# A change to a kernel

A Trainium2 kernel in raw Bass. Each change is traced through the code before it is run; then its result is given, and at the end why.

## The inputs

From the reference program:

~~~python
kernel_name = 'mk_xattn_ffn_d2_seqx_r8_e258b0'
~~~

The reference program's inputs, by name, type and shape:

~~~text
x: float32 [4, 256, 256]
ctx_1024: float32 [4, 256, 128]
fside_BxS2xS2_0: float32 [4, 256, 256]
L0_xattn_Wq: float32 [128, 128]
L0_xattn_bq: float32 [128]
L0_xattn_Wk: float32 [128, 128]
L0_xattn_bk: float32 [128]
L0_ffn_w_fc: float32 [1024, 256]
L0_ffn_w_proj: float32 [256, 1024]
L1_ffn_Wq: float32 [256, 512]
L1_ffn_keys: float32 [4, 128, 2, 64]
L1_ffn_e_down: float32 [2048, 256]
L1_ffn_e_up: float32 [2048, 256]
~~~

## The kernel

This version passes the check below. Parts that the changes do not touch are left out, as marked.

~~~python
from contextlib import ExitStack
import concourse.bass as bass
import numpy as np
from concourse import mybir
ALU = mybir.AluOpType
ACT = mybir.ActivationFunctionType
F32 = mybir.dt.float32
F32R = mybir.dt.float32r
BF16 = mybir.dt.bfloat16
U32 = mybir.dt.uint32
AX = mybir.AxisListType
P = 128
MAGIC = 12582912.0
LN_EPS = 1e-5
SQ_EPS = 1e-6
SQ_MAX = 127.0
# ... lines 17 to 24 left out
def build(nc, x, ctx_1024, fside, wq0, bq0, wk0, bk0, w_fc, w_proj, wq1, keys, e_down, e_up, out):
    B, S, D = x.shape
    C = ctx_1024.shape[2]
    HID = w_fc.shape[0]
    H, NK, _, DK = keys.shape
    E = e_down.shape[0]
    K = 8
    NT = B * S // P
    TPB = S // P
    EROWS = E // NK
    NS = len(SHRINKS)
    CH = 1024
    NBLK = CH // TB_BLOCK
    NCH = 2 * HID * D // P // CH
    NU = NCH * NS
    ctx = ExitStack()
    with ctx:
        def sb(name, shape, dt=F32):
            return ctx.enter_context(nc.sbuf_tensor(name, shape, dt))
        def sem(name):
            return ctx.enter_context(nc.semaphore(name))
        X = sb("X", [P, NT, D])
        CTX = sb("CTX", [P, NT, C])
        GUW = sb("GUW", [P, NT, D])
        ctxT = sb("ctxT", [P, B * S])
        XN = sb("XN", [P, NT, D])
# ... lines 51 to 56 left out
        ident = sb("ident", [P, P])
        identb = sb("identb", [P, P], BF16)
        nidentr = sb("nidentr", [P, P], F32R)
        ones = sb("ones", [P, P])
        magic_bf = sb("magic_bf", [P, 1])
        nmagic = sb("nmagic", [P, 1])
# ... lines 63 to 72 left out
        ARENA = 33 * 1024
        arena = sb("arena", [P, ARENA])
        def cut(at, n, dt=F32):
            v = arena[:, at:at + n]
            return v if dt == F32 else v.bitcast(dt)
        KI = 1024
        W = cut(0, 4 * KI)
        W1T = cut(4 * KI, 2 * KI).rearrange("p (k o) -> p k o", k=2)
        W2T = cut(6 * KI, 2 * KI).rearrange("p (k o) -> p k o", k=HID // P)
        h2T = cut(8 * KI, 8 * KI).rearrange("p (k t) -> p k t", k=HID // P)
# ... lines 83 to 91 left out
        KY = cut(28 * KI, 512).rearrange("p (h c) -> p h c", h=H)
# ... lines 93 to 95 left out
        errm = cut(30 * KI + 512, NBLK * NS).rearrange("p (b j) -> p b j", b=NBLK)
        qs = cut(30 * KI + 768, 10 * NBLK).rearrange("p (s b) -> p s b", s=10)
# ... lines 98 to 117 stand in the diff
        iotaI = cut(13 * KI, 2 * KI, BF16).rearrange("p (j g) -> p j g", g=32)
        oh = cut(15 * KI, 2 * KI, BF16).rearrange("p (j g) -> p j g", g=32)
        msk = cut(17 * KI, 1 * KI, BF16).rearrange("p (j g) -> p j g", g=32)
        wc = cut(18 * KI, 3 * KI, BF16).rearrange("p (c j g) -> p c j g", c=3, g=32)
        xT4 = cut(21 * KI, 1 * KI).rearrange("p (s k t) -> p s k t", s=2, k=2)
        qT4 = cut(22 * KI, 2 * KI).rearrange("p (s h t) -> p s h t", s=2, h=H)
# ... lines 124 to 128 left out
        m_xs = sb("m_xs", [P, B, 2])
        sm = sb("sm", [P, B, 2, 2])
        tmpa = sb("tmpa", [P, B, 2])
        tmpb = sb("tmpb", [P, B, 2])
        rsc = sb("rsc", [P, B, 4])
        rin = sb("rin", [P, B, 4])
        m_a = sb("m_a", [P, B])
        sm2 = sb("sm2", [P, B, 2])
        t2a = sb("t2a", [P, B])
        t2b = sb("t2b", [P, B])
        rsc2 = sb("rsc2", [P, B, 4])
# ... lines 140 to 146 left out
        fin = sb("fin", [P, H, K])
        pk = sb("pk", [P, H, K], U32)
        pab = sb("pab", [P, 2, H, K], U32)
        pabf = sb("pabf", [P, 2, H, K])
        isel = sb("isel", [P, 2, H, K])
        hi = sb("hi", [P, H, K])
# ... lines 153 to 159 stand in the diff
            return bank[i][:, :].rearrange("p (a n) -> p a n", a=2)
        ld = {n: sem("ld_" + n) for n in ("x", "ctx", "guw", "w0", "b0", "wfc", "wproj", "wq1", "keys", "ed", "eu")}
        s_const = sem("s_const")
# ... lines 163 to 177 stand in the diff
        def _(sp):
            sp.dma_start(CTX[:, :, :], ctx_1024.rearrange("b (n p) c -> p (b n) c", p=P)).then_inc(ld["ctx"], 16)
# ... lines 180 to 183 left out
            sp.dma_start(X[:, :, :], x.rearrange("b (n p) d -> p (b n) d", p=P)).then_inc(ld["x"], 16)
# ... lines 185 to 187 left out
            sp.dma_start(GUW[:, :, :], fside.rearrange("b (n p) d -> p (b n) d", p=P)).then_inc(ld["guw"], 16)
# ... lines 189 to 201 left out
        def _(pool):
            n = [0]
            def link(ins):
                n[0] += 1
                ins.then_inc(s_pool, 1)
                pool.wait_ge(s_pool, n[0])
# ... lines 208 to 225 left out
            def square_hidden(i):
                m, half = i // 2, i % 2
                pool.wait_ge(s["f1_e"], i + 1)
                pool.tensor_tensor(h2T[:, m, half * 512:half * 512 + 512], hr[:, i % 2, :], hr[:, i % 2, :],
                                   ALU.mult).then_inc(s["hsq"], 1)
# ... lines 231 to 235 left out
            for g in range(NU):
                pool.wait_ge(s["squared"], g + 1)
# ... lines 238 to 240 left out
                pool.tensor_tensor(qf[:, g % 2], sq[:, :, 0:32], sq[:, :, 32:64], ALU.add).then_inc(s["folded"], 1)
                if g % NS == 8 and g // NS + 1 < NCH:
                    split(g // NS + 1)
                if 27 <= g < 35:
# ... lines 245 to 255 stand in the diff
                for k in range(2):
                    for n in range(2):
                        last = pe.transpose(dst[:, k, n * P:n * P + P], src[:, n, k * P:k * P + P], idn)
                return last
            pe.wait_ge(s_const, 1)
# ... lines 261 to 375 left out
                if 41 <= g < 49:
                    ffn1(g - 33)
# ... lines 378 to 453 stand in the diff
                    if i:
                        pe.wait_ge(s["d_q_e"], 2 * b + 1)
# ... lines 456 to 460 left out
                    last.then_inc(s["d_q_t"], 1)
            def sims(b, n):
                t = 2 * b + n
                pe.wait_ge(s["d_q_e"], 2 * b + 2)
                if t:
                    pe.wait_ge(s["d_simread"], t)
# ... lines 467 to 471 left out
                last.then_inc(s["d_sim_t"], 1)
            def experts(b, lo, hi_):
                for i in range(lo, hi_):
                    g = 8 * b + i
                    if g >= 2:
                        pe.wait_ge(s["d_g_e"], g - 1)
                    for r in range(2):
                        for k in range(2):
                            at = (2 * i + r) * P
                            last = pe.matmul(bk2(4 + i % 2)[:, r, :], EDT[:, k, at:at + P], xT4[:, b % 2, k, :],
                                             start=(k == 0), stop=(k == 1))
                    last.then_inc(s["d_g_t"], 1)
# ... lines 484 to 489 stand in the diff
                        pe.wait_ge(s["d_c_e"], u - 1)
                    for g8 in range(8):
                        g = 8 * q + g8
                        for c in range(3):
# ... lines 494 to 526 stand in the diff
            for i in range(2):
                act.wait_ge(s["ctxT_t"], i + 1)
                act.copy(ctxT[:, i * 512:i * 512 + 512], bank[1 + i][:, :]).then_inc(s["ctxT_e"], 1)
            act.wait_ge(s["w0T_t"], 1)
            act.copy(W0[:, 2:4, :], bank[0][:, 0:2 * P].rearrange("p (w c) -> p w c", w=2)).then_inc(s["w0T_e"], 1)
            act.wait_ge(s["keyT_t"], 1)
            act.copy(keysT[:, :, :], bank[3].rearrange("p (h c) -> p h c", h=H)).then_inc(s["keyT_e"], 1)
            act.wait_ge(ld["b0"], 32)
            for w in range(2):
                for half in range(2):
                    act.wait_ge(s["qk_t"], 2 * w + half + 1)
                    act.activation(qkT[:, w, half * 512:half * 512 + 512], bank[2 * w + half], ACT.Identity,
                                   bias=(bq, bk)[w][:, 0:1]).then_inc(s["qk_e"], 1)
            def std(b, n, name):
                act.wait_ge(s[name + "_var"], b + 1)
                act.activation(rstd[:, n * b:n * b + n], mv[:, n * b:n * b + n, 1], ACT.Sqrt,
                               bias=lneps[:, 0:1]).then_inc(s[name + "_std"], 1)
# ... lines 544 to 590 left out
            for g in range(NU):
# ... lines 592 to 615 left out
                    relu(g - 26)
# ... lines 617 to 659 stand in the diff
                for i in range(2):
                    act.wait_ge(s["d_q_t"], 2 * b + i + 1)
                    act.copy(qT4[:, b % 2, 2 * i:2 * i + 2, :], bk2(6)).then_inc(s["d_q_e"], 1)
            def gate(b, lo, hi_):
                for i in range(lo, hi_):
                    g = 8 * b + i
                    act.wait_ge(s["d_g_t"], g + 1)
# ... lines 667 to 678 stand in the diff
            def link(ins):
                n[0] += 1
                ins.then_inc(s_dve, 1)
                dve.wait_ge(s_dve, n[0])
            def ln_stats(b, nt, name):
                for t in range(nt * b, nt * b + nt):
                    ins = dve.bn_stats(stats[:, t, :], X[:, t, :])
                link(ins)
                for t in range(nt * b, nt * b + nt):
                    ins = dve.bn_aggr(mv[:, t, :], stats[:, t, :])
                ins.then_inc(s[name + "_var"], 1)
            def ln_apply(b, nt, name):
                if nt == NT:
                    dve.wait_ge(s[name + "_std"], 1)
                else:
                    dve.wait_ge(s[name + "_std"], b + 1)
                link(dve.reciprocal(rstd[:, nt * b:nt * b + nt], rstd[:, nt * b:nt * b + nt]))
                for t in range(nt * b, nt * b + nt):
                    ins = dve.tensor_scalar(XN[:, t, :], X[:, t, :], mv[:, t, 0:1], rstd[:, t:t + 1],
                                            ALU.subtract, ALU.mult)
                    if nt == NT and t % 2:
                        ins.then_inc(s[name], 1)
                if nt != NT:
                    ins.then_inc(s[name], 1)
# ... lines 703 to 764 left out
            for g in range(NU):
# ... lines 766 to 777 left out
                if g == 5:
                    dve.wait_ge(s["ctxT_e"], 2)
                    dve.tensor_reduce(m_w2[:, :], ctxT[:, :].rearrange("p (b t) -> p b t", b=B), AX.X, ALU.max,
                                      apply_absolute_value=True)
                if g == 9:
                    for b in range(B):
                        dve.wait_ge(s["attn_t"], b + 1)
                        xb = X[:, 2 * b:2 * b + 2, :]
# ... lines 786 to 789 left out
                if g == 12:
# ... lines 791 to 795 left out
                    for b in range(B):
                        ln_apply(b, 2, "ln2")
# ... lines 798 to 800 left out
                    quantise(g // NS - 1)
# ... lines 802 to 906 stand in the diff
                        ins = dve.max(s12[:, h, a, :], bank[a][:, h * NK:h * NK + NK])
                link(ins)
                for h in range(H):
# ... lines 910 to 915 stand in the diff
                for h in range(H):
                    ins = dve.max(fin[:, h, :], flat[:, h, :])
                link(ins)
                for h in range(H):
                    ins = dve.max_index(pk[:, h, :], fin[:, h, :], flat[:, h, :])
                dve.tensor_scalar(coef[:, :, :], fin[:, :, :], 0.0, None, ALU.max)
# ... lines 922 to 927 stand in the diff
                i8 = iota8[:, 0, :].unsqueeze(1).to_broadcast([P, H * K, K])
                for a in range(2):
                    e3 = eqs.rearrange("p h k j -> p (h k) j")
                    sel = pabf[:, a].rearrange("p h k -> p (h k)").unsqueeze(2).to_broadcast([P, H * K, K])
                    link(dve.tensor_tensor(e3, i8, sel, ALU.is_equal))
# ... lines 933 to 935 left out
                pv = pack[:, :, :].rearrange("p f (h k) -> p f h k", h=H)
                link(dve.tensor_scalar(hi[:, :, :], isel[:, 0], float(EROWS), float(NK - 1), ALU.is_ge, ALU.mult))
                dve.tensor_tensor(pv[:, 1], isel[:, 1], hi[:, :, :], ALU.max)
                dve.tensor_scalar(pv[:, 0], isel[:, 0], float(EROWS - 1), slot16[:, 0:1], ALU.min, ALU.add)
                link(dve.tensor_copy(pv[:, 2], coef[:, :, :]))
# ... lines 941 to 955 stand in the diff
                b, i = t // 2, t % 2
                dve.wait_ge(s["d_g_e"], 8 * b + 8)
                if t >= 2:
                    dve.wait_ge(s["d_up_t"], t - 1)
                gv = G[:, b % 2, :, i * P:i * P + P].rearrange("p e (s g) -> p g s e", s=4)
                pv = PR[:, i, :, :].rearrange("p e (s g) -> p g s e", s=4)
                for q in range(4):
                    dve.wait_ge(s["d_c_t"], 4 * t + q + 1)
                    cv = bank[2 + q % 2][:, :].rearrange("p (g s e) -> p g s e", g=8, s=4)
                    dve.tensor_tensor(pv[:, 8 * q:8 * q + 8], cv, gv[:, 8 * q:8 * q + 8], ALU.mult
                                      ).then_inc(s["d_c_e"], 1)
            def result(t):
                dve.wait_ge(s["d_up_t"], t + 1)
# ... lines 969 to 979 stand in the diff
def kernel(**inputs):
# ... lines 981 to 994 left out
~~~

## The check

Each version is built for the chip and then run in the instruction-level simulator with its race detector on. The run must end, and the outputs must be finite and agree with the reference within bounds. A version can fail by a data race, a semaphore race, a deadlock, NaN or inf, wrong values, a read of memory that it has not written, or a refusal by the build. The simulator fills memory that was never written with NaN and refuses most reads of bytes that still belong to an earlier tile.

## Change 1, to the kernel above

~~~diff
--- before.py
+++ after.py
@@ -98,20 +98,23 @@
         qkT = cut(8 * KI, 2 * KI).rearrange("p (w t) -> p w t", w=2)
         att = cut(10 * KI, 2 * KI).rearrange("p (n m) -> p n m", n=NT)
         attT = cut(12 * KI, 2 * KI).rearrange("p (n m) -> p n m", n=NT)
-        xs = cut(0, 2 * KI).rearrange("p (n d) -> p n d", n=NT)
-        ws = cut(2 * KI, 2 * KI).rearrange("p (n d) -> p n d", n=NT)
-        xwq = cut(4 * KI, 2 * KI, BF16).rearrange("p (b w n d) -> p b w n d", b=B, w=2, n=2)
-        xwT = cut(6 * KI, 2 * KI, BF16).rearrange("p (b w k t) -> p b w k t", b=B, w=2, k=2)
-        hh = cut(8 * KI, 2 * KI).rearrange("p (n o) -> p n o", n=NT)
-        wsb = cut(10 * KI, 1 * KI).rearrange("p (b o) -> p b o", b=B)
-        sg = cut(11 * KI, 1 * KI).rearrange("p (n i) -> p n i", n=NT)
-        av = cut(12 * KI, 1 * KI).rearrange("p (n i) -> p n i", n=NT)
-        a2 = cut(13 * KI, 2 * KI).rearrange("p (b w n i) -> p b w n i", b=B, w=2, n=2)
-        a2q = cut(15 * KI, 1 * KI, BF16).rearrange("p (b w n i) -> p b w n i", b=B, w=2, n=2)
-        a2T = cut(16 * KI, 1 * KI, BF16).rearrange("p (b w t) -> p b w t", b=B, w=2)
-        dg = cut(18 * KI, 2 * KI).rearrange("p (b k r c) -> p b k r c", b=B, k=2, r=2)
-        dw = cut(20 * KI, 1 * KI).rearrange("p (b k c) -> p b k c", b=B, k=2)
-        yy = cut(22 * KI, 2 * KI).rearrange("p (n o) -> p n o", n=NT)
+        def cset(at, n, dt=F32):
+            return arena[:, 25 * KI:33 * KI].rearrange("p (s n) -> p s n", s=2)[:, :, at:at + n] if dt == F32 else \
+                arena[:, 25 * KI:33 * KI].bitcast(dt).rearrange("p (s n) -> p s n", s=2)[:, :, 2 * at:2 * at + 2 * n]
+        xs = cset(0, 512).rearrange("p s (n d) -> p s n d", n=2)
+        ws = cset(512, 512).rearrange("p s (n d) -> p s n d", n=2)
+        hh = xs
+        yy = ws
+        xwq = cset(1024, 512, BF16).rearrange("p s (w n d) -> p s w n d", w=2, n=2)
+        a2 = cset(1024, 512).rearrange("p s (w n i) -> p s w n i", w=2, n=2)
+        xwT = cset(1536, 512, BF16).rearrange("p s (w k t) -> p s w k t", w=2, k=2)
+        wsb = cset(2048, 256)
+        sg = cset(2304, 256).rearrange("p s (n i) -> p s n i", n=2)
+        av = cset(2560, 256).rearrange("p s (n i) -> p s n i", n=2)
+        a2q = cset(2816, 256, BF16).rearrange("p s (w n i) -> p s w n i", w=2, n=2)
+        a2T = cset(3072, 256, BF16).rearrange("p s (w t) -> p s w t", w=2)
+        dg = cset(3328, 512).rearrange("p s (k r c) -> p s k r c", k=2, r=2)
+        dw = cset(3840, 256).rearrange("p s (k c) -> p s k c", k=2)
         G = cut(0, 8 * KI).rearrange("p (s e t) -> p s e t", s=2, e=EROWS)
         PR = cut(8 * KI, 4 * KI).rearrange("p (s e t) -> p s e t", s=2, e=EROWS)
         iotaJ = cut(12 * KI, 1 * KI, BF16).rearrange("p (j g) -> p j g", g=32)
@@ -153,7 +156,7 @@
         coef = sb("coef", [P, H, K])
         cres = sb("cres", [P, H, K])
         pack = sb("pack", [P, 5, H * K], BF16)
-        packT = sb("packT", [P, 5, H * K], BF16)
+        packT = ctxT[:, 0:5 * H * K].bitcast(BF16).rearrange("p (s f k) -> p s f k", s=2, f=5)
         pair = [ctx.enter_context(nc.psum_tensor(f"pair{i}", [P, 1024], F32)) for i in range(4)]
         bank = [pair[i // 2][:, i % 2 * 512:i % 2 * 512 + 512] for i in range(8)]
         def bk2(i):
@@ -163,15 +166,18 @@
         s_pool = sem("s_pool")
         s_dve = sem("s_dve")
         s_act = sem("s_act")
+        F2_BANK = (4, 5, 2, 3)
         names = """w0T_t w0T_e ctxT_t ctxT_e keyT_t keyT_e qk_t qk_e energy_t negmax probs_exp probs xT_t xT_e
             attT_t attT_e attn_t x1 ln1_var ln1_std ln1 guwT_t guwT_e ln2_var ln2_std ln2 x2T_t x2T_e edT_t edT_e
             scaled absolute part1 part2 y_act y_dve clipped diff squared folded reduced wquant wT_t wT_e f1_t f1_e hsq f2_t x2
-            ln3_var ln3_std ln3 c_xT_t c_ratio c_root c_diag c_bc_t c_pre c_quant c_qT_t c_qT_e c_h_t c_wsb c_h
-            c_silu c_a c_aT_t c_ratio2 c_root2 c_diag2 c_bc2_t c_pre2 c_quant2 c_q2T_t c_q2T_e c_y_t c_wsb2 x3
-            ln4_var ln4_std ln4 d_xT_t d_xT_e d_q_t d_q_e d_sim_t d_simread d_g_t d_g_e d_onehot d_c_t d_c_e
+            ln3_var ln3_std ln3 c_xT_t c_ratio c_root c_diag c_bc_t c_pre c_quant c_qT_t c_qT_e c_ws_t c_h_t c_wsb c_h
+            c_silu c_a c_aT_t c_ratio2 c_root2 c_diag2 c_bc2_t c_pre2 c_quant2 c_q2T_t c_q2T_e c_ws2_t c_y_t c_wsb2 x3
+            ln4_var ln4_std ln4 d_xT_t d_xT_e d_q_t d_q_e d_sim_t d_simread d_g_t d_g_e d_packed d_mask d_onehot d_onehot_p d_c_t d_c_e
             d_up_t d_y stored0 stored1""".split()
         s = {n: sem("s_" + n) for n in names}
         block = ctx.enter_context(nc.Block())
+        def cbank(b):
+            return 7 if b == 1 else 6
         def on_act(g):
             return 0 < g < NU and g % 2 == 1
         @block.sync
@@ -245,11 +251,18 @@
                     square_hidden(g - 27)
                 if 43 <= g < 51:
                     square_hidden(g - 35)
-            pool.wait_ge(s["x3"], B)
+            pool.wait_ge(s["x2"], B)
             pool.iota(iotaJ, pattern=[[1, 64], [0, 32]], base=0, channel_multiplier=0,
                       allow_small_or_imprecise_dtypes=True)
             pool.iota(iotaI, pattern=[[1, P], [0, 32]], base=0, channel_multiplier=0,
                       allow_small_or_imprecise_dtypes=True).then_inc(s_const, 1)
+            pool.wait_ge(s_const, 2)
+            for t in range(NT):
+                pool.wait_ge(s["d_mask"], t + 1)
+                if t:
+                    pool.wait_ge(s["d_c_t"], 4 * t)
+                pool.tensor_tensor(wc[:, 2], msk, packT[:, t % 2, 4, :].unsqueeze(1).to_broadcast([P, 64, 32]),
+                                   ALU.mult).then_inc(s["d_onehot_p"], 1)
         @block.tensor
         def _(pe):
             def t4(dst, src, idn):
@@ -378,76 +391,79 @@
             w_transposed(NCH - 1)
             pe.wait_ge(s["wT_e"], 8)
             pe.wait_ge(s["hsq"], 16)
-            for b in range(B):
-                if b < 2:
-                    pe.wait_ge(s["squared"], NU - 1)
-                else:
-                    pe.wait_ge(s["squared"], NU)
+            def ffn2(b):
+                pe.wait_ge(s["squared"], NU)
                 for n in range(2):
                     at = b * S + n * P
                     for k in range(HID // P):
-                        last = pe.matmul(bk2(4 + b)[:, n, :], h2T[:, k, at:at + P], W2T[:, k, :],
+                        last = pe.matmul(bk2(F2_BANK[b])[:, n, :], h2T[:, k, at:at + P], W2T[:, k, :],
                                          start=(k == 0), stop=(k == HID // P - 1))
                 last.then_inc(s["f2_t"], 1)
-            for b in range(B):
+            def c_x_transposed(b):
                 pe.wait_ge(s["ln3"], b + 1)
-                t4(bk2(b), XN[:, 2 * b:2 * b + 2, :], ident[:, :]).then_inc(s["c_xT_t"], 1)
-            for b in range(B):
+                if b >= 2:
+                    pe.wait_ge(s["x3"], b - 1)
+                    pe.wait_ge(s["d_q_e"], 2 * (b - 2) + 4)
+                t4(bk2(cbank(b)), XN[:, 2 * b:2 * b + 2, :], ident[:, :]).then_inc(s["c_xT_t"], 1)
+            def c_factors(b):
                 pe.wait_ge(s["c_diag"], b + 1)
-                pe.wait_ge(s["x2"], b + 1)
                 for k in range(2):
                     for r in range(2):
-                        last = pe.matmul(bk2(4 + b)[:, r, k * P:k * P + P], ones[:, :], dg[:, b, k, r, :],
+                        last = pe.matmul(bk2(cbank(b))[:, r, k * P:k * P + P], ones[:, :], dg[:, b % 2, k, r, :],
                                          start=True, stop=True)
                 last.then_inc(s["c_bc_t"], 1)
-            for b in range(B):
+            def c_quantised_transposed(b):
                 pe.wait_ge(s["c_quant"], b + 1)
-                qv = bank[b][:, :].bitcast(BF16).rearrange("p (w k t) -> p w k t", w=2, k=2)
+                qv = bank[cbank(b)].bitcast(BF16).rearrange("p (w k t) -> p w k t", w=2, k=2)
                 for w in range(2):
-                    last = t4(qv[:, w], xwq[:, b, w], identb[:, :])
+                    last = t4(qv[:, w], xwq[:, b % 2, w], identb[:, :])
                 last.then_inc(s["c_qT_t"], 1)
-            for b in range(B):
+            def c_row_scales(b):
                 pe.wait_ge(s["c_qT_e"], b + 1)
+                for k in range(2):
+                    last = pe.matmul(bank[cbank(b)][:, k * P:k * P + P], ones[:, :], dw[:, b % 2, k, :],
+                                     start=True, stop=True)
+                last.then_inc(s["c_ws_t"], 1)
+            def c_first(b):
+                pe.wait_ge(s["c_wsb"], b + 1)
                 for n in range(2):
                     for k in range(2):
-                        pe.matmul(bk2(b)[:, n, :], xwT[:, b, 0, k, n * P:n * P + P], xwT[:, b, 1, k, :],
-                                  start=(k == 0), stop=(k == 1))
-                pe.wait_ge(s["c_pre"], b + 1)
-                for k in range(2):
-                    last = pe.matmul(bank[4 + b][:, k * P:k * P + P], ones[:, :], dw[:, b, k, :],
-                                     start=True, stop=True)
+                        last = pe.matmul(bk2(cbank(b))[:, n, :], xwT[:, b % 2, 0, k, n * P:n * P + P],
+                                         xwT[:, b % 2, 1, k, :], start=(k == 0), stop=(k == 1))
                 last.then_inc(s["c_h_t"], 1)
-            for b in range(B):
+            def c_a_transposed(b):
                 pe.wait_ge(s["c_a"], b + 1)
                 for n in range(2):
-                    last = pe.transpose(bank[b][:, n * P:n * P + P], av[:, 2 * b + n, :], ident[:, :])
+                    last = pe.transpose(bank[cbank(b)][:, n * P:n * P + P], av[:, b % 2, n, :], ident[:, :])
                 last.then_inc(s["c_aT_t"], 1)
-            for b in range(B):
+            def c_factors2(b):
                 pe.wait_ge(s["c_diag2"], b + 1)
                 for r in range(2):
-                    last = pe.matmul(bank[4 + b][:, r * P:r * P + P], ones[:, :], dg[:, b, 0, r, :],
+                    last = pe.matmul(bank[cbank(b)][:, r * P:r * P + P], ones[:, :], dg[:, b % 2, 0, r, :],
                                      start=True, stop=True)
                 last.then_inc(s["c_bc2_t"], 1)
-            for b in range(B):
+            def c_quantised2_transposed(b):
                 pe.wait_ge(s["c_quant2"], b + 1)
-                qv = bank[b][:, 0:256].bitcast(BF16).rearrange("p (w n t) -> p w n t", w=2, n=2)
+                qv = bank[cbank(b)][:, 0:256].bitcast(BF16).rearrange("p (w n t) -> p w n t", w=2, n=2)
                 for w in range(2):
                     for n in range(2):
-                        last = pe.transpose(qv[:, w, n, :], a2q[:, b, w, n, :], identb[:, :])
+                        last = pe.transpose(qv[:, w, n, :], a2q[:, b % 2, w, n, :], identb[:, :])
                 last.then_inc(s["c_q2T_t"], 1)
-            for b in range(B):
+            def c_row_scales2(b):
                 pe.wait_ge(s["c_q2T_e"], b + 1)
+                for k in range(2):
+                    last = pe.matmul(bank[cbank(b)][:, k * P:k * P + P], ones[:, :], dw[:, b % 2, k, :],
+                                     start=True, stop=True)
+                last.then_inc(s["c_ws2_t"], 1)
+            def c_second(b):
+                pe.wait_ge(s["c_wsb2"], b + 1)
                 for n in range(2):
-                    pe.matmul(bk2(b)[:, n, :], a2T[:, b, 0, n * P:n * P + P], a2T[:, b, 1, :], start=True, stop=True)
-                pe.wait_ge(s["c_pre2"], b + 1)
-                for k in range(2):
-                    last = pe.matmul(bank[4 + b][:, k * P:k * P + P], ones[:, :], dw[:, b, k, :],
+                    last = pe.matmul(bk2(cbank(b))[:, n, :], a2T[:, b % 2, 0, n * P:n * P + P], a2T[:, b % 2, 1, :],
                                      start=True, stop=True)
                 last.then_inc(s["c_y_t"], 1)
             def pre(b):
                 pe.wait_ge(s["ln4"], b + 1)
-                if b:
-                    pe.wait_ge(s["d_q_e"], 2 * b)
+                pe.wait_ge(s["x3"], max(b + 1, min(2, B)))
                 t4(bk2(6), XN[:, 2 * b:2 * b + 2, :], ident[:, :]).then_inc(s["d_xT_t"], 1)
                 pe.wait_ge(s["d_xT_e"], b + 1)
                 for i in range(2):
@@ -484,6 +500,7 @@
             def scatter(b, n):
                 t = 2 * b + n
                 pe.wait_ge(s["d_onehot"], t + 1)
+                pe.wait_ge(s["d_onehot_p"], t + 1)
                 for q in range(4):
                     u = 4 * t + q
                     if u >= 2:
@@ -494,33 +511,92 @@
                             last = pe.matmul(bank[2 + q % 2][:, g8 * 64:g8 * 64 + 64], oh[:, :, g], wc[:, c, :, g],
                                              start=(c == 0), stop=(c == 2))
                     last.then_inc(s["d_c_t"], 1)
-            def up(b, n):
+            def up(b, n, lo, hi_):
                 t = 2 * b + n
-                pe.wait_ge(s["d_c_e"], 4 * t + 4)
-                if t:
-                    pe.wait_ge(s["d_y"], t)
-                for e in range(EROWS):
+                if lo == 0:
+                    pe.wait_ge(s["d_c_e"], 4 * t + 4)
+                    if t:
+                        pe.wait_ge(s["d_y"], t)
+                    else:
+                        pe.wait_ge(s["x3"], 2)
+                for e in range(lo, hi_):
                     last = pe.matmul(bk2(7)[:, n, :], PR[:, n, e, :], EU[:, e, :], start=(e == 0),
                                      stop=(e == EROWS - 1))
-                last.then_inc(s["d_up_t"], 1)
+                if hi_ == EROWS:
+                    last.then_inc(s["d_up_t"], 1)
             pe.wait_ge(ld["wq1"], 16)
             pe.wait_ge(ld["eu"], 16)
-            pe.wait_ge(s["x3"], B)
+            ffn2(0)
+            ffn2(1)
+            c_x_transposed(0)
+            ffn2(2)
+            c_factors(0)
+            c_x_transposed(1)
+            ffn2(3)
+            c_quantised_transposed(0)
+            c_factors(1)
+            c_row_scales(0)
+            c_first(0)
+            c_quantised_transposed(1)
+            c_row_scales(1)
+            c_first(1)
+            c_a_transposed(0)
+            c_a_transposed(1)
+            c_factors2(0)
+            c_factors2(1)
+            c_quantised2_transposed(0)
+            c_quantised2_transposed(1)
+            c_row_scales2(0)
+            c_second(0)
+            c_row_scales2(1)
+            c_second(1)
             pre(0)
             sims(0, 0)
             experts(0, 0, 8)
             for b in range(B):
+                ahead, mlp = b + 1 < B, b + 2 < B
                 sims(b, 1)
                 scatter(b, 0)
-                up(b, 0)
-                if b + 1 < B:
+                if ahead:
                     pre(b + 1)
-                    experts(b + 1, 0, 4)
+                if mlp:
+                    c_x_transposed(b + 2)
+                up(b, 0, 0, EROWS // 2)
+                if mlp:
+                    c_factors(b + 2)
+                up(b, 0, EROWS // 2, EROWS)
+                if ahead:
+                    experts(b + 1, 0, 2)
+                if mlp:
+                    c_quantised_transposed(b + 2)
+                if ahead:
+                    experts(b + 1, 2, 3)
+                if mlp:
+                    c_row_scales(b + 2)
+                if ahead:
+                    experts(b + 1, 3, 4)
+                if mlp:
+                    c_first(b + 2)
                 scatter(b, 1)
-                if b + 1 < B:
+                if mlp:
+                    c_a_transposed(b + 2)
+                if ahead:
                     sims(b + 1, 0)
-                    experts(b + 1, 4, 8)
-                up(b, 1)
+                    experts(b + 1, 4, 6)
+                if mlp:
+                    c_factors2(b + 2)
+                if ahead:
+                    experts(b + 1, 6, 7)
+                if mlp:
+                    c_quantised2_transposed(b + 2)
+                if ahead:
+                    experts(b + 1, 7, 8)
+                if mlp:
+                    c_row_scales2(b + 2)
+                up(b, 1, 0, EROWS // 2)
+                if mlp:
+                    c_second(b + 2)
+                up(b, 1, EROWS // 2, EROWS)
         @block.scalar
         def _(act):
             act.wait_ge(s_const, 1)
@@ -617,43 +693,39 @@
                 if 42 <= g < 50:
                     relu(g - 34)
             weights_out(NCH - 1)
-            for b in range(B):
-                std(b, 2, "ln3")
-            for b in range(B):
+            def c_root(b):
                 act.wait_ge(s["c_ratio"], b + 1)
                 act.activation(sm[:, b, 1, :], tmpa[:, b, :], ACT.Sqrt).then_inc(s["c_root"], 1)
-            for b in range(B):
+            def c_integers(b):
                 act.wait_ge(s["c_pre"], b + 1)
-                act.activation(xwq[:, b, 0], xs[:, 2 * b:2 * b + 2, :], ACT.Identity, bias=nmagic[:, 0:1])
-                act.activation(xwq[:, b, 1], ws[:, 2 * b:2 * b + 2, :], ACT.Identity,
+                act.activation(xwq[:, b % 2, 0], xs[:, b % 2], ACT.Identity, bias=nmagic[:, 0:1])
+                act.activation(xwq[:, b % 2, 1], ws[:, b % 2], ACT.Identity,
                                bias=nmagic[:, 0:1]).then_inc(s["c_quant"], 1)
-            for b in range(B):
+            def c_integers_out(b):
                 act.wait_ge(s["c_qT_t"], b + 1)
-                act.copy(xwT[:, b].rearrange("p w k t -> p (w k t)"), bank[b][:, :].bitcast(BF16)
+                act.copy(xwT[:, b % 2].rearrange("p w k t -> p (w k t)"), bank[cbank(b)].bitcast(BF16)
                          ).then_inc(s["c_qT_e"], 1)
-            for b in range(B):
-                act.wait_ge(s["c_h_t"], b + 1)
-                act.copy(wsb[:, b, :], bank[4 + b][:, 0:256]).then_inc(s["c_wsb"], 1)
-            for b in range(B):
+            def c_row_scales_out(b):
+                act.wait_ge(s["c_ws_t"], b + 1)
+                act.copy(wsb[:, b % 2, :], bank[cbank(b)][:, 0:256]).then_inc(s["c_wsb"], 1)
+            def c_silu(b):
                 act.wait_ge(s["c_h"], b + 1)
-                act.activation(sg[:, 2 * b:2 * b + 2, :], hh[:, 2 * b:2 * b + 2, 0:C], ACT.Silu
-                               ).then_inc(s["c_silu"], 1)
-            for b in range(B):
+                act.activation(sg[:, b % 2], hh[:, b % 2, :, 0:C], ACT.Silu).then_inc(s["c_silu"], 1)
+            def c_root2(b):
                 act.wait_ge(s["c_ratio2"], b + 1)
                 act.activation(sm2[:, b, 1:2], t2a[:, b:b + 1], ACT.Sqrt).then_inc(s["c_root2"], 1)
-            for b in range(B):
+            def c_integers2(b):
                 act.wait_ge(s["c_pre2"], b + 1)
-                act.activation(a2q[:, b].rearrange("p w n i -> p (w n i)"), a2[:, b].rearrange("p w n i -> p (w n i)"),
+                act.activation(a2q[:, b % 2].rearrange("p w n i -> p (w n i)"),
+                               a2[:, b % 2].rearrange("p w n i -> p (w n i)"),
                                ACT.Identity, bias=nmagic[:, 0:1]).then_inc(s["c_quant2"], 1)
-            for b in range(B):
+            def c_integers2_out(b):
                 act.wait_ge(s["c_q2T_t"], b + 1)
-                act.copy(a2T[:, b].rearrange("p w t -> p (w t)"), bank[b][:, 0:256].bitcast(BF16)
+                act.copy(a2T[:, b % 2].rearrange("p w t -> p (w t)"), bank[cbank(b)][:, 0:256].bitcast(BF16)
                          ).then_inc(s["c_q2T_e"], 1)
-            for b in range(B):
-                act.wait_ge(s["c_y_t"], b + 1)
-                act.copy(wsb[:, b, :], bank[4 + b][:, 0:256]).then_inc(s["c_wsb2"], 1)
-            for b in range(B):
-                std(b, 2, "ln4")
+            def c_row_scales2_out(b):
+                act.wait_ge(s["c_ws2_t"], b + 1)
+                act.copy(wsb[:, b % 2, :], bank[cbank(b)][:, 0:256]).then_inc(s["c_wsb2"], 1)
             def queries(b):
                 act.wait_ge(s["d_xT_t"], b + 1)
                 act.copy(xT4[:, b % 2], bk2(6)).then_inc(s["d_xT_e"], 1)
@@ -667,12 +739,71 @@
                     if b >= 2:
                         act.wait_ge(s["d_c_e"], 8 * (b - 1))
                     act.activation(G[:, b % 2, 2 * i:2 * i + 2, :], bk2(4 + i % 2), ACT.Silu).then_inc(s["d_g_e"], 1)
-            act.wait_ge(s["x3"], B)
+            std(0, 2, "ln3")
+            std(1, 2, "ln3")
+            c_root(0)
+            std(2, 2, "ln3")
+            c_root(1)
+            std(3, 2, "ln3")
+            c_integers(0)
+            c_integers_out(0)
+            c_row_scales_out(0)
+            c_integers(1)
+            c_integers_out(1)
+            c_row_scales_out(1)
+            c_silu(0)
+            c_silu(1)
+            c_root2(0)
+            c_root2(1)
+            c_integers2(0)
+            c_integers2(1)
+            c_integers2_out(0)
+            c_row_scales2_out(0)
+            c_integers2_out(1)
+            c_row_scales2_out(1)
+            std(0, 2, "ln4")
+            std(1, 2, "ln4")
             queries(0)
             gate(0, 0, 8)
-            for b in range(1, B):
-                queries(b)
-                gate(b, 0, 8)
+            for b in range(B):
+                ahead, mlp = b + 1 < B, b + 2 < B
+                if ahead:
+                    queries(b + 1)
+                if mlp:
+                    c_root(b + 2)
+                if ahead:
+                    gate(b + 1, 0, 1)
+                if mlp:
+                    c_integers(b + 2)
+                if ahead:
+                    gate(b + 1, 1, 2)
+                if mlp:
+                    c_integers_out(b + 2)
+                if ahead:
+                    gate(b + 1, 2, 3)
+                if mlp:
+                    c_row_scales_out(b + 2)
+                if ahead:
+                    gate(b + 1, 3, 4)
+                if mlp:
+                    c_silu(b + 2)
+                if ahead:
+                    gate(b + 1, 4, 5)
+                if mlp:
+                    c_root2(b + 2)
+                if ahead:
+                    gate(b + 1, 5, 6)
+                if mlp:
+                    c_integers2(b + 2)
+                if ahead:
+                    gate(b + 1, 6, 7)
+                if mlp:
+                    c_integers2_out(b + 2)
+                if ahead:
+                    gate(b + 1, 7, 8)
+                if mlp:
+                    c_row_scales2_out(b + 2)
+                    std(b + 2, 2, "ln4")
         @block.vector
         def _(dve):
             n = [0]
@@ -802,105 +933,104 @@
             for g in range(NU - 3, NU):
                 sum_error(g)
             quantise(NCH - 1)
-            for b in range(B):
+            def x2(b):
                 dve.wait_ge(s["f2_t"], b + 1)
                 xb = X[:, 2 * b:2 * b + 2, :]
-                dve.tensor_tensor(xb, xb, bk2(4 + b), ALU.add).then_inc(s["x2"], 1)
+                dve.tensor_tensor(xb, xb, bk2(F2_BANK[b]), ALU.add).then_inc(s["x2"], 1)
                 dve.wait_ge(s["x2"], b + 1)
                 ln_stats(b, 2, "ln3")
-            for b in range(B):
-                ln_apply(b, 2, "ln3")
-            for b in range(B):
+            def c_ratio(b):
                 dve.wait_ge(s["c_xT_t"], b + 1)
-                link(dve.tensor_reduce(m_xs[:, b, :], bk2(b), AX.X, ALU.max, apply_absolute_value=True))
+                link(dve.tensor_reduce(m_xs[:, b, :], bk2(cbank(b)), AX.X, ALU.max, apply_absolute_value=True))
                 dve.tensor_scalar(tmpa[:, b, :], m_xs[:, b, :], SQ_EPS, None, ALU.max)
                 link(dve.tensor_scalar(tmpb[:, b, :], m_ws[:, b, :], SQ_EPS, None, ALU.max))
                 link(dve.reciprocal(tmpb[:, b, :], tmpb[:, b, :]))
                 dve.tensor_tensor(tmpa[:, b, :], tmpa[:, b, :], tmpb[:, b, :], ALU.mult).then_inc(s["c_ratio"], 1)
-            for b in range(B):
+            def c_diag(b):
                 dve.wait_ge(s["c_root"], b + 1)
                 link(dve.tensor_scalar(sm[:, b, 1, :], sm[:, b, 1, :], SQ_EPS, None, ALU.max))
                 link(dve.reciprocal(sm[:, b, 0, :], sm[:, b, 1, :]))
                 for k in range(2):
                     for r in range(2):
-                        ins = dve.tensor_scalar(dg[:, b, k, r, :], ident[:, :], sm[:, b, r, k:k + 1], None, ALU.mult)
+                        ins = dve.tensor_scalar(dg[:, b % 2, k, r, :], ident[:, :], sm[:, b, r, k:k + 1], None,
+                                                ALU.mult)
                 ins.then_inc(s["c_diag"], 1)
             def row_scales(m, inv):
                 link(dve.tensor_scalar(m, m, SQ_EPS, float(np.float32(1.0 / SQ_MAX)), ALU.max, ALU.mult))
                 link(dve.reciprocal(inv, m))
-            for b in range(B):
+            def c_round(b):
                 dve.wait_ge(s["c_bc_t"], b + 1)
                 sl = slice(2 * b, 2 * b + 2)
-                dve.tensor_tensor(xs[:, sl, :], XN[:, sl, :], bk2(4 + b)[:, 0:1, :].to_broadcast([P, 2, D]), ALU.mult)
-                link(dve.tensor_tensor(ws[:, sl, :], GUW[:, sl, :], bk2(4 + b)[:, 1:2, :].to_broadcast([P, 2, D]),
-                                       ALU.mult))
-                dve.tensor_reduce(rsc[:, b, 0:2], xs[:, sl, :], AX.X, ALU.max, apply_absolute_value=True)
-                link(dve.tensor_reduce(rsc[:, b, 2:4], ws[:, sl, :], AX.X, ALU.max, apply_absolute_value=True))
+                xv, wv = xs[:, b % 2], ws[:, b % 2]
+                bc = bk2(cbank(b))
+                dve.tensor_tensor(xv, XN[:, sl, :], bc[:, 0:1, :].to_broadcast([P, 2, D]), ALU.mult)
+                link(dve.tensor_tensor(wv, GUW[:, sl, :], bc[:, 1:2, :].to_broadcast([P, 2, D]), ALU.mult))
+                dve.tensor_reduce(rsc[:, b, 0:2], xv, AX.X, ALU.max, apply_absolute_value=True)
+                link(dve.tensor_reduce(rsc[:, b, 2:4], wv, AX.X, ALU.max, apply_absolute_value=True))
                 row_scales(rsc[:, b, :], rin[:, b, :])
-                for w, v in enumerate((xs, ws)):
+                for w, v in enumerate((xv, wv)):
                     for i in range(2):
-                        vt = v[:, 2 * b + i, :]
-                        ins = dve.tensor_scalar(vt, vt, rin[:, b, 2 * w + i:2 * w + i + 1], SQ_MAX, ALU.mult, ALU.min)
+                        ins = dve.tensor_scalar(v[:, i, :], v[:, i, :], rin[:, b, 2 * w + i:2 * w + i + 1], SQ_MAX,
+                                                ALU.mult, ALU.min)
                 link(ins)
                 for k in range(2):
-                    dve.tensor_scalar(dw[:, b, k, :], ident[:, :], rsc[:, b, 2 + k:3 + k], None, ALU.mult)
-                dve.tensor_scalar(xs[:, sl, :], xs[:, sl, :], -SQ_MAX, MAGIC, ALU.max, ALU.add)
-                dve.tensor_scalar(ws[:, sl, :], ws[:, sl, :], -SQ_MAX, MAGIC, ALU.max, ALU.add
-                                  ).then_inc(s["c_pre"], 1)
-            for b in range(B):
-                dve.wait_ge(s["c_wsb"], b + 1)
+                    dve.tensor_scalar(dw[:, b % 2, k, :], ident[:, :], rsc[:, b, 2 + k:3 + k], None, ALU.mult)
+                dve.tensor_scalar(xv, xv, -SQ_MAX, MAGIC, ALU.max, ALU.add)
+                dve.tensor_scalar(wv, wv, -SQ_MAX, MAGIC, ALU.max, ALU.add).then_inc(s["c_pre"], 1)
+            def c_h(b):
+                dve.wait_ge(s["c_h_t"], b + 1)
+                dve.wait_ge(s["c_quant"], b + 1)
                 for i in range(2):
-                    ins = dve.scalar_tensor_tensor(hh[:, 2 * b + i, :], bk2(b)[:, i, :], rsc[:, b, i:i + 1],
-                                                   wsb[:, b, :], ALU.mult, ALU.mult)
+                    ins = dve.scalar_tensor_tensor(hh[:, b % 2, i, :], bk2(cbank(b))[:, i, :], rsc[:, b, i:i + 1],
+                                                   wsb[:, b % 2, :], ALU.mult, ALU.mult)
                 ins.then_inc(s["c_h"], 1)
-            for b in range(B):
+            def c_a(b):
                 dve.wait_ge(s["c_silu"], b + 1)
-                sl = slice(2 * b, 2 * b + 2)
-                dve.tensor_tensor(av[:, sl, :], sg[:, sl, :], hh[:, sl, C:2 * C], ALU.mult).then_inc(s["c_a"], 1)
-            for b in range(B):
+                dve.tensor_tensor(av[:, b % 2], sg[:, b % 2], hh[:, b % 2, :, C:2 * C], ALU.mult
+                                  ).then_inc(s["c_a"], 1)
+            def c_ratio2(b):
                 dve.wait_ge(s["c_aT_t"], b + 1)
-                link(dve.tensor_reduce(m_a[:, b:b + 1], bank[b][:, 0:256], AX.X, ALU.max, apply_absolute_value=True))
+                link(dve.tensor_reduce(m_a[:, b:b + 1], bank[cbank(b)][:, 0:256], AX.X, ALU.max,
+                                       apply_absolute_value=True))
                 dve.tensor_scalar(t2a[:, b:b + 1], m_a[:, b:b + 1], SQ_EPS, None, ALU.max)
                 link(dve.tensor_scalar(t2b[:, b:b + 1], m_w2[:, b:b + 1], SQ_EPS, None, ALU.max))
                 link(dve.reciprocal(t2b[:, b:b + 1], t2b[:, b:b + 1]))
                 dve.tensor_tensor(t2a[:, b:b + 1], t2a[:, b:b + 1], t2b[:, b:b + 1], ALU.mult
                                   ).then_inc(s["c_ratio2"], 1)
-            for b in range(B):
+            def c_diag2(b):
                 dve.wait_ge(s["c_root2"], b + 1)
                 link(dve.tensor_scalar(sm2[:, b, 1:2], sm2[:, b, 1:2], SQ_EPS, None, ALU.max))
                 link(dve.reciprocal(sm2[:, b, 0:1], sm2[:, b, 1:2]))
                 for r in range(2):
-                    ins = dve.tensor_scalar(dg[:, b, 0, r, :], ident[:, :], sm2[:, b, r:r + 1], None, ALU.mult)
+                    ins = dve.tensor_scalar(dg[:, b % 2, 0, r, :], ident[:, :], sm2[:, b, r:r + 1], None, ALU.mult)
                 ins.then_inc(s["c_diag2"], 1)
-            for b in range(B):
+            def c_round2(b):
                 dve.wait_ge(s["c_bc2_t"], b + 1)
                 sl = slice(2 * b, 2 * b + 2)
-                bc = bank[4 + b][:, 0:256].rearrange("p (r c) -> p r c", r=2)
-                dve.tensor_tensor(a2[:, b, 0], av[:, sl, :], bc[:, 0:1, :].to_broadcast([P, 2, C]), ALU.mult)
-                link(dve.tensor_tensor(a2[:, b, 1], CTX[:, sl, :], bc[:, 1:2, :].to_broadcast([P, 2, C]), ALU.mult))
-                a4 = a2[:, b].rearrange("p w n i -> p (w n) i")
+                bc = bank[cbank(b)][:, 0:256].rearrange("p (r c) -> p r c", r=2)
+                dve.tensor_tensor(a2[:, b % 2, 0], av[:, b % 2], bc[:, 0:1, :].to_broadcast([P, 2, C]), ALU.mult)
+                link(dve.tensor_tensor(a2[:, b % 2, 1], CTX[:, sl, :], bc[:, 1:2, :].to_broadcast([P, 2, C]),
+                                       ALU.mult))
+                a4 = a2[:, b % 2].rearrange("p w n i -> p (w n) i")
                 link(dve.tensor_reduce(rsc2[:, b, :], a4, AX.X, ALU.max, apply_absolute_value=True))
                 row_scales(rsc2[:, b, :], rin2[:, b, :])
                 for i in range(4):
                     ins = dve.tensor_scalar(a4[:, i, :], a4[:, i, :], rin2[:, b, i:i + 1], SQ_MAX, ALU.mult, ALU.min)
                 link(ins)
                 for k in range(2):
-                    dve.tensor_scalar(dw[:, b, k, :], ident[:, :], rsc2[:, b, 2 + k:3 + k], None, ALU.mult)
+                    dve.tensor_scalar(dw[:, b % 2, k, :], ident[:, :], rsc2[:, b, 2 + k:3 + k], None, ALU.mult)
                 dve.tensor_scalar(a4, a4, -SQ_MAX, MAGIC, ALU.max, ALU.add).then_inc(s["c_pre2"], 1)
-            for b in range(B):
-                dve.wait_ge(s["c_wsb2"], b + 1)
+            def x3(b):
+                dve.wait_ge(s["c_y_t"], b + 1)
                 for i in range(2):
-                    ins = dve.scalar_tensor_tensor(yy[:, 2 * b + i, :], bk2(b)[:, i, :], rsc2[:, b, i:i + 1],
-                                                   wsb[:, b, :], ALU.mult, ALU.mult)
+                    ins = dve.scalar_tensor_tensor(yy[:, b % 2, i, :], bk2(cbank(b))[:, i, :], rsc2[:, b, i:i + 1],
+                                                   wsb[:, b % 2, :], ALU.mult, ALU.mult)
                 link(ins)
                 xb = X[:, 2 * b:2 * b + 2, :]
-                dve.tensor_tensor(xb, xb, yy[:, 2 * b:2 * b + 2, :], ALU.add).then_inc(s["x3"], 1)
+                dve.tensor_tensor(xb, xb, yy[:, b % 2], ALU.add).then_inc(s["x3"], 1)
                 dve.wait_ge(s["x3"], b + 1)
                 ln_stats(b, 2, "ln4")
-            for b in range(B):
-                ln_apply(b, 2, "ln4")
-            dve.wait_ge(s_const, 2)
-            def route(t):
+            def top8(t):
                 dve.wait_ge(s["d_sim_t"], t + 1)
                 for h in range(H):
                     for a in range(2):
@@ -910,6 +1040,7 @@
                     for a in range(2):
                         ins = dve.max_index(i12[:, h, a, :], s12[:, h, a, :], bank[a][:, h * NK:h * NK + NK])
                 ins.then_inc(s["d_simread"], 1)
+            def pair_top8(t):
                 link(dve.tensor_tensor(sums, s12[:, :, 0, :].unsqueeze(3).to_broadcast([P, H, K, K]),
                                        s12[:, :, 1, :].unsqueeze(2).to_broadcast([P, H, K, K]), ALU.add))
                 flat = sums.rearrange("p h k j -> p h (k j)")
@@ -922,6 +1053,7 @@
                 dve.wait_ge(s["d_simread"], t + 1)
                 dve.tensor_copy(i12f[:, :, :, :], i12[:, :, :, :])
                 link(ins)
+            def look_up(t):
                 dve.tensor_scalar(pab[:, 0], pk[:, :, :], 3, None, ALU.logical_shift_right)
                 link(dve.tensor_scalar(pab[:, 1], pk[:, :, :], 7, None, ALU.bitwise_and))
                 link(dve.tensor_copy(pabf[:, :, :, :], pab[:, :, :, :]))
@@ -941,15 +1073,20 @@
                 link(dve.tensor_tensor(cres[:, :, :], coef[:, :, :], pv[:, 2], ALU.subtract))
                 link(dve.tensor_copy(pv[:, 3], cres[:, :, :]))
                 link(dve.tensor_tensor(pv[:, 4], cres[:, :, :], pv[:, 3], ALU.subtract))
-                link(dve.transpose(packT[:, :, :].rearrange("p f k -> p (f k)"),
-                                   pack[:, :, :].rearrange("p f k -> p (f k)")))
+                dve.transpose(packT[:, t % 2].rearrange("p f k -> p (f k)"),
+                              pack[:, :, :].rearrange("p f k -> p (f k)")).then_inc(s["d_packed"], 1)
+            def one_hots(t):
+                dve.wait_ge(s["d_packed"], t + 1)
                 def over(f, cols):
-                    return packT[:, f, :].unsqueeze(1).to_broadcast([P, cols, 32])
+                    return packT[:, t % 2, f, :].unsqueeze(1).to_broadcast([P, cols, 32])
                 if t:
                     dve.wait_ge(s["d_c_t"], 4 * t)
+                if t:
+                    dve.wait_ge(s["d_onehot_p"], t)
+                dve.tensor_tensor(msk, iotaJ, over(0, 64), ALU.is_equal).then_inc(s["d_mask"], 1)
                 dve.tensor_tensor(oh, iotaI, over(1, P), ALU.is_equal)
-                link(dve.tensor_tensor(msk, iotaJ, over(0, 64), ALU.is_equal))
-                for c in range(3):
+                dve.wait_ge(s["d_mask"], t + 1)
+                for c in range(2):
                     ins = dve.tensor_tensor(wc[:, c], msk, over(2 + c, 64), ALU.mult)
                 ins.then_inc(s["d_onehot"], 1)
             def weigh(t):
@@ -969,11 +1106,71 @@
                 if t >= 2:
                     dve.wait_ge(s[f"stored{t % 2}"], 16 * (t // 2))
                 dve.tensor_tensor(yo[:, t % 2, :], X[:, t, :], bk2(7)[:, t % 2, :], ALU.add).then_inc(s["d_y"], 1)
-            for t in range(NT):
-                route(t)
+            x2(0)
+            ln_apply(0, 2, "ln3")
+            x2(1)
+            c_ratio(0)
+            ln_apply(1, 2, "ln3")
+            c_diag(0)
+            x2(2)
+            c_ratio(1)
+            c_round(0)
+            c_diag(1)
+            x2(3)
+            c_round(1)
+            c_h(0)
+            for b in (2, 3):
+                ln_apply(b, 2, "ln3")
+            c_h(1)
+            for step in (c_a, c_ratio2, c_diag2, c_round2, x3):
+                step(0)
+                step(1)
+            for b in (0, 1):
+                ln_apply(b, 2, "ln4")
+            dve.wait_ge(s_const, 2)
+            top8(0)
+            pair_top8(0)
+            look_up(0)
+            one_hots(0)
+            for b in range(B):
+                ahead, mlp = b + 1 < B, b + 2 < B
+                t = 2 * b
+                if b:
+                    result(t - 1)
                 weigh(t)
-                if t:
-                    result(t - 1)
+                top8(t + 1)
+                if mlp:
+                    c_ratio(b + 2)
+                pair_top8(t + 1)
+                if mlp:
+                    c_diag(b + 2)
+                look_up(t + 1)
+                if mlp:
+                    c_round(b + 2)
+                one_hots(t + 1)
+                result(t)
+                if mlp:
+                    c_h(b + 2)
+                weigh(t + 1)
+                if mlp:
+                    c_a(b + 2)
+                if ahead:
+                    top8(t + 2)
+                if mlp:
+                    c_ratio2(b + 2)
+                if ahead:
+                    pair_top8(t + 2)
+                if mlp:
+                    c_diag2(b + 2)
+                if ahead:
+                    look_up(t + 2)
+                if mlp:
+                    c_round2(b + 2)
+                if ahead:
+                    one_hots(t + 2)
+                if mlp:
+                    x3(b + 2)
+                    ln_apply(b + 2, 2, "ln4")
             result(NT - 1)
 _INS = ["x", "ctx_1024", "fside_BxS2xS2_0", "L0_xattn_Wq", "L0_xattn_bq", "L0_xattn_Wk", "L0_xattn_bk",
         "L0_ffn_w_fc", "L0_ffn_w_proj", "L1_ffn_Wq", "L1_ffn_keys", "L1_ffn_e_down", "L1_ffn_e_up"]
~~~

### Trace

1. Hunks in order.
- Arena views: the c-stage buffers become `cset` views of arena 25K..33K, two sets of 4096 words. `hh = xs`, `yy = ws`, and `xwq` and `a2` share offset 1024.
- `packT` becomes a bf16 view of `ctxT[:, 0:5*H*K]`, two slots.
- New semaphores `c_ws_t, c_ws2_t, d_packed, d_mask, d_onehot_p`; `F2_BANK = (4,5,2,3)`; `cbank` is 7 for b=1, else 6.
- Pool: iotas wait `x2` instead of `x3`; Pool computes `wc[:, 2]`.
- PE: ffn2 and the c steps become functions, interleaved with pre, sims, experts, scatter and a split `up`. `pre` drops its `d_q_e` wait.
- ACT: same functions, interleaved with `gate`.
- DVE: `route` splits into top8, pair_top8, look_up and one_hots; c steps interleave.

2. Shapes. F2_BANK gives B=4; S=256 and NT=8 fit. Offsets run 0,512,1024,1536,2048,2304,2560,2816,3072,3328(+512),3840(+256)=4096, exactly one set. `xwq`: 512 words are 1024 bf16 = 2·2·256. `a2T`: 512 bf16 = 2·256. `packT`: H·K=32, 160 words are 320 bf16 = 2·5·32. All fit, and the arena does not grow.

3. Do `cset` bytes still hold FFN data? KY (28K), errm (30K+512) and qs lie inside. The first write is `dg` in c_diag(0), after `x2(0)` waits `f2_t` 1. PE issues ffn2(0) after `wT_e` 8, `hsq` 16 and `squared` NU, and DVE has run `quantise(NCH - 1)`. The printed FFN users are finished. Views in lines 83-91, 93-95 and 124-128 are left out, so overlap of 25K..33K with route scratch cannot be read here; xT4 and qT4 end at 24K.

4. Sharing inside a set. `hh` overwrites `xs`, which ACT reads in c_integers; c_h has `dve.wait_ge(s["c_quant"], b + 1)`. `a2` overwrites `xwq`, read by PE transposes; c_round2 follows c_bc2_t, issued later on PE. `yy` over `ws`: ACT's read finished at `c_quant`. `dw` is rewritten in c_round2 after PE read it for `c_ws_t`, which precedes c_h_t. `wsb` is rewritten by ACT after c_ws2_t, downstream of c_h. No overlap remains.

5. Reuse of set 0 by b=2. c_diag(2), c_round(2) and c_a(2) are on DVE after x3(0), which saw c_y_t 1, so PE's reads of dg and dw are past. ACT's `wsb` write waits c_ws_t 3, behind `pe.wait_ge(s["x3"], b - 1)` with b=2, so DVE's read in x3(0) is done. a2T is rewritten after c_q2T_t 3, later on PE than c_second(0); matmuls complete in program order. b=3 repeats this with x3 ≥ 2.

6. Banks 2 and 3 for ffn2(2), ffn2(3). c_x_transposed(0) precedes them and waits `ln3` 1, which DVE raises only after quantise. ACT's evictions are behind wT_e 8 and `f1_e` via hsq. Bank 6 is first taken after squared NU. Later experts (4,5) and scatter (2,3) follow x2(3), which DVE runs before c_round(1). Closed by those waits.

7. Within a c chain bank 6 or 7 alternates: factors wait c_diag (after the c_ratio read), quantised transposes wait c_quant (after c_round), row scales wait c_qT_e, first waits c_wsb, a-transposes wait c_a (after c_h), factors2 wait c_diag2, then c_quant2, c_q2T_e, c_wsb2. Each overwrite has its reader's signal, so no PE write meets a read in the bank.

8. Bank 6 between chains and `pre`. Does the dropped `d_q_e` wait expose pre(1)? sims(0,0) already waited d_q_e 2 on PE. cxT(2) waits d_q_e 4, i.e. queries(1) complete; pre(2) waits x3 ≥ 3; cxT(3) waits d_q_e 6; pre(3) waits x3 ≥ 4. Bank 7: `up(0,0)` waits x3 ≥ 2, past chain 1.

9. Split `up`. Between its halves PE writes bank 6 only (c_factors, c_second). The Trainium skill's PSUM page says a starting matmul clears accumulate bits only in its own bank; bank 7's partial sum survives. up(b,1) starts after up(b,0) stopped and after `d_y` t.

10. Prologue deadlock check. DVE x2(2) needs f2_t 3, which PE issues before c_factors(0). c_ratio(1) needs c_xT_t 2, behind c_diag 1, already given. ACT std(3) needs ln3_var 4 from x2(3); f2_t 4 comes after cxT(1), not after c_quant. Then c_integers(0) gives c_quant 1, PE runs c_quantised_transposed(0) and c_factors(1), and c_round(1) proceeds. Chains 0 and 1 finish in matching order.

11. Loop, b=0. pre(1) is answered by queries(1); cxT(3rd count) by c_ratio(2), then ACT c_root(2), c_diag(2), PE c_factors(2) after half of up(0,0), whose d_c_e 4 is from weigh(0). experts g=8,9 need d_g_e 7,8; cqT(2) needs c_quant 3, after gate g=8. g=10 needs 9, g=11 needs 10; c_first(2) needs c_wsb 3, after gate g=10, already computed. g=12,13 need 11,12; factors2 need c_root2 after gate g=12; g=14 needs 13; q2T(2) needs c_quant2 after gate g=13; g=15 needs 14. row_scales2 needs c_q2T_e after gate g=14. c_second needs c_wsb2 after gate g=15, whose matmuls precede it. Every gate has its expert earlier.

12. b=1, 2 and the last. DVE's result(1) needs d_up_t 2, issued after c_second(2), which needs only c_round2(2), earlier on DVE. pre(2) needs ln4 3, reached through ACT std(2,"ln4"). gate(2) needs d_c_e 8, gate(3) needs 16, both from earlier iterations. At b=3 only sims, scatter and up remain, ending in result(7). No cycle.

13. Pool product. Is `msk` rewritten while Pool reads? one_hots(t) waits `d_onehot_p` t first. Pool writes `wc[:, 2]` after d_mask t+1 and d_c_t 4t, and PE waits both d_onehot and d_onehot_p. packT slot t%2 is rewritten by look_up(t+2), after one_hots(t+1) waited d_onehot_p t+1. All operands are SBUF bf16, legal for GpSimd. one_hots waits d_packed before reading, so the removed `link` is replaced.

14. Early iotas. iotaJ and iotaI (12K..15K) lie on h2T, read by ffn2; `pool.wait_ge(s["x2"], B)` needs f2_t 4, so every read is over. The old `av`, `a2` at 12K..15K have moved away. ctxT's printed readers (g==5 reduction, the attention projection) precede look_up(0) by the whole FFN.

15. Split route. s12 is covered by the link after max; d_simread is still waited in pair_top8 before i12 is copied; pk and fin are linked before look_up. `flat` stays in one function, and inserted c steps touch other tiles.

16. Forecast: no fault appears in the printed lines. The riskiest new access is bank 6, shared by query work and the c chains, closed by `pe.wait_ge(s["d_q_e"], 2 * (b - 2) + 4)` and the `x3` wait in `pre`. The remaining doubt is the unprinted arena views above 24K. The version should pass.

Verdict before the run: it passes the check (chance of passing: 84 in 100).

### Result

The version passed the check.

## Why change 1 passed

A near version failed with a data race:

~~~text
PsumBankConflict: PSUM bank conflict (core 0): DVE READ(pair3) and the earlier PE WRITE(pair3) both use PSUM bank 7, partitions 0-31, and nothing orders them: the earlier instruction is PE instruction #646 and engine DVE is only synchronized with PE instructions through #638.
Prior Instruction I-1336 :  PE Matmult out=[dt.float32@pair3_set+896:[[1024, 128], [1, 128]]] in=[dt.float32@ident_set:[[128, 128], [1, 128]], dt.float32@XN_set+896:[[2048, 128], [1, 128]]] start_tensor_calc=True stop_tensor_calc=True is_transpose=True tile_size=(128, 128) tile_position=(0, 0)  update:S[s_c_xT_t]++1
[cut]
~~~

From that version to this one:

~~~diff
--- before.py
+++ after.py
@@ -167,5 +167,5 @@
         s_dve = sem("s_dve")
         s_act = sem("s_act")
-        F2_BANK = (4, 5, 7, 3)
+        F2_BANK = (4, 5, 2, 3)
         names = """w0T_t w0T_e ctxT_t ctxT_e keyT_t keyT_e qk_t qk_e energy_t negmax probs_exp probs xT_t xT_e
             attT_t attT_e attn_t x1 ln1_var ln1_std ln1 guwT_t guwT_e ln2_var ln2_std ln2 x2T_t x2T_e edT_t edT_e
~~~

The easiest place to break is the bank that holds `ffn2(b)`'s output until `x2(b)` reads it. PE issues `ffn2(2)`, `c_factors(0)`, then `c_x_transposed(1)`, which writes bank 7 (`return 7 if b == 1 else 6`) and for b=1 waits only for `ln3` 2. DVE raises that in `ln_apply(1, 2, "ln3")`, before `c_diag(0)` and `x2(2)`. The transpose and the read by `x2(2)` are therefore unordered.

With `F2_BANK = (4, 5, 7, 3)` both use bank 7. The message fits. `pair3_set+896` is bank 7, column 384, and `XN_set+896` is tile 3, second half, so the write is the last transpose of `c_x_transposed(1)`. PE #638 fits the end of `ffn2(2)`, which `x2(2)` waits for. Four factor matmuls and four transposes then lead to #646. The message as shown, cut short, does not print the DVE instruction; it is likely the add in `x2(2)`.

`F2_BANK = (4, 5, 2, 3)` puts that output in bank 2. Among printed lines PE next writes bank 2 in `scatter(0, 0)`, behind `pe.wait_ge(s["d_onehot"], t + 1)`, and DVE issues `one_hots(0)` after all four `x2` calls. The rule that two engines may not use one bank and quadrant unordered comes from the message and the Trainium skill's PSUM page.

On a chip. No chip run of this version is shown, and a pass in the simulator leaves that open.

The trace in hindsight. The forecast was right. Step 6 decided it: it placed `ffn2(2)` and `ffn2(3)` in banks 2 and 3 and put the scatter after `x2(3)`.

Step 7 is false in "Within a c chain bank 6 or 7 alternates". `cbank(b)` is fixed within a chain: 7 for b=1, 6 for b=0, 2 and 3. Its list of waits stands.

Step 16 named bank 6 as the riskiest access. The near run broke at bank 7, between `x2(2)` and `c_x_transposed(1)`.

Step 3 left the unprinted arena views open, and the pass settles that doubt for the simulator. The `f1_e` eviction in step 6 and the `ctxT` readers in step 14 also rested partly on left-out lines.

To carry over. When phases that ran one after another are interleaved on PE, check for each PSUM bank that the next PE writer waits, directly or through another engine, on something that each engine reading the bank (here DVE or ACT) signals after its last read of that bank; an earlier count such as `ln3` 2 does not cover a read issued after it.
